# A change to a kernel

A Trainium2 kernel in Tile for eight cores. Each change is traced through the code before it is run; then its result is given, and at the end why.

## The inputs

From the reference program:

~~~python
kernel_name = 'mk_adaln_d1_jaxref_r8_0d29f3'
_drawn_inputs = setup_float32
def setup_float32(seed: int=0):
    np.random.seed(seed)
    _w = jnp.asarray
    def _L0_attn_setup():
        import jax, jax.numpy as jnp
        import numpy as np
        EPS = 1.1920929e-07
        def _rms(x):
            return x * jax.lax.rsqrt(jnp.mean(x * x, axis=-1, keepdims=True) + EPS)
        key = jax.random.key(0)
        k0, k1, k2, k3 = jax.random.split(key, 4)
        B, S, D, DFF = (4, 256, 256, 1024)
        x = jax.random.normal(k0, (B, S, D), dtype=jnp.float32)
        w_qkv = jax.random.normal(k1, (3 * D, D), dtype=jnp.float32) * 0.02
        w_swiglu = jax.random.normal(k2, (2 * DFF, D), dtype=jnp.float32) * 0.02
        w_out = jax.random.normal(k3, (D, DFF), dtype=jnp.float32) * 0.02
        return {'x': x, 'w_qkv': w_qkv, 'w_swiglu': w_swiglu, 'w_out': w_out}
    _L0_attn_in = _L0_attn_setup()
    def _L0_ffn_setup():
        import jax, jax.numpy as jnp
        import numpy as np
        DIM_IN = 256
        DIM_HIDDEN = 1024
        key = jax.random.key(0)
        k_x, k_g, k_u, k_d = jax.random.split(key, 4)
        s_in = 1.0 / np.sqrt(DIM_IN)
        s_hid = 1.0 / np.sqrt(DIM_HIDDEN)
        x = jax.random.normal(k_x, (4, 256, DIM_IN), dtype=jnp.float32)
        w_gate = jax.random.uniform(k_g, (DIM_HIDDEN, DIM_IN), jnp.float32, -s_in, s_in)
        w_up = jax.random.uniform(k_u, (DIM_HIDDEN, DIM_IN), jnp.float32, -s_in, s_in)
        w_down = jax.random.uniform(k_d, (DIM_IN, DIM_HIDDEN), jnp.float32, -s_hid, s_hid)
        return {'x': x, 'w_gate': w_gate, 'w_up': w_up, 'w_down': w_down}
    _L0_ffn_in = _L0_ffn_setup()
    _L0_c = _w((lambda *s: np.random.randn(*s).astype(np.float32) * 0.05)(1, 256))
    _L0_wmod = _w((lambda *s: np.random.randn(*s).astype(np.float32) * 0.05)(256, 6 * 256) * 256 ** (-0.5))
    _d = {'L0_attn_x': _L0_attn_in['x'], 'L0_attn_w_qkv': _L0_attn_in['w_qkv'], 'L0_attn_w_swiglu': _L0_attn_in['w_swiglu'], 'L0_attn_w_out': _L0_attn_in['w_out'], 'L0_ffn_w_gate': _L0_ffn_in['w_gate'], 'L0_ffn_w_up': _L0_ffn_in['w_up'], 'L0_ffn_w_down': _L0_ffn_in['w_down'], 'L0_c': _L0_c, 'L0_wmod': _L0_wmod}
    _x0 = _d['L0_attn_x']
    _d['L0_attn_x'] = jax.random.normal(jax.random.fold_in(jax.random.key(0), 1), (1, 2048, 256), dtype=_x0.dtype)
    del _x0
    return _d
def setup_float32(seed=0):
    import zlib
    import numpy as np
    out = dict(_drawn_inputs(seed))
    spreads = {}
    factors = {'L0_attn_w_qkv': 8.0,
     'L0_attn_w_swiglu': 8.0,
     'L0_attn_w_out': 8.0,
     'L0_ffn_w_gate': 8.0,
     'L0_ffn_w_up': 8.0,
     'L0_ffn_w_down': 8.0}
    for name, (base, spread) in spreads.items():
        noise = np.random.default_rng([zlib.crc32(name.encode()), seed]).standard_normal(out[name].shape)
        drawn = base * np.exp(spread * noise) if base else spread * noise
        out[name] = jnp.asarray(drawn.astype(out[name].dtype))
    for name, factor in factors.items():
        out[name] = (out[name] * factor).astype(out[name].dtype)
    return out
def setup_inputs():
    return {k: jnp.asarray(v).astype(jnp.bfloat16) for k, v in setup_float32(0).items()}
~~~

## The kernel

This version passes the check below.

~~~python
import concourse.bass as bass
from concourse import mybir
from concourse.libnrt import PhysicalAddress, logical_to_physical_core_id
from concourse.kernels.custom_comms.operand import get_peer_info
F32 = mybir.dt.float32
BF = mybir.dt.bfloat16
ALU = mybir.AluOpType
AF = mybir.ActivationFunctionType
ET = mybir.EngineType
CORES = 8
P = 128
D = 256
H = 1024
RMS_EPS = 1.1920929e-07
QK_SCALE = 4096.0
EPS2 = QK_SCALE * QK_SCALE * RMS_EPS
LN_EPS = 1e-05
GROUP = [list(range(CORES))]
ALL = ("core_a", "core_b", "hbm")
PIECES = ((0, 1, 8), (1, 1, 4), (1, 4, 8))
def input_shard_spec():
    return {
        "L0_attn_x": (None, ALL, None),
        "L0_attn_w_swiglu": (ALL, None),
        "L0_attn_w_out": (None, ALL),
        "L0_ffn_w_gate": (ALL, None),
        "L0_ffn_w_up": (ALL, None),
        "L0_ffn_w_down": (None, ALL),
    }
def _to_rank0(arm):
    base = arm.logical - arm.logical % CORES
    at = lambda r: PhysicalAddress.from_phys(
        logical_to_physical_core_id(base + r, arm.node_id_4) % 128, node_id=arm.node_id_4
    )
    return arm.logical % CORES, at
def kernel(tc, ins, outs):
    nc = tc.nc
    pe, act, dve, pool, sp = nc.tensor, nc.scalar, nc.vector, nc.gpsimd, nc.sync
    x_d = ins["L0_attn_x"]
    out = outs[0]
    with (
        tc.sbuf_pool(name="sb", bufs=1) as sb,
        tc.psum_pool(name="ps", bufs=1) as ps,
        tc.manual_schedule(engines={ET.PE, ET.Activation, ET.DVE}),
    ):
        def S(name, shape, dt=F32):
            return sb.tile(shape, dt, name=name)
        def B(i, name, shape, dt=F32):
            return ps.tile(list(shape), dt, name=name, tag=f"b{i}", bufs=1)
        x = S("x", [P, 2, D], BF)
        c_sb = S("c_sb", [P, 2], BF)
        wqkv = S("wqkv", [P, 6, D], BF)
        wqkv_v = ins["L0_attn_w_qkv"].rearrange("(c p) d -> p c d", p=P)
        wmod_v = ins["L0_wmod"].rearrange("(p k) (s c) -> p k s c", k=2, s=6)
        wmod_a = S("wmod_a", [P, 2, 2, D], BF)
        wmod_g = S("wmod_g", [P, 2, 2, D], BF)
        wmod_b = S("wmod_b", [P, 2, 2, D], BF)
        wsw = S("wsw", [P, 2, D], BF)
        wsh = S("wsh", [P, 4, D], BF)
        sp.dma_start(out=x[:], in_=x_d[0].rearrange("(t p) d -> p t d", p=P))
        act.dma_start(out=c_sb[:], in_=ins["L0_c"][0].rearrange("(p k) -> p k", k=2))
        act.preload_act_table_set("natural_log_exp_and_others")
        sp.dma_start(out=wqkv[:, 2:6], in_=wqkv_v[:, 2:6])
        sp.dma_start(out=wmod_a[:], in_=wmod_v[:, :, 0:2])
        sp.dma_start(out=wsw[:], in_=ins["L0_attn_w_swiglu"].rearrange("(i p) d -> p i d", p=P))
        sp.dma_start(out=wqkv[:, 0:2], in_=wqkv_v[:, 0:2])
        sp.dma_start(out=wmod_g[:], in_=wmod_v[:, :, 2:6:3])
        for i, w in ((0, "attn_w_out"), (3, "ffn_w_down")):
            sp.dma_start(
                out=wsh[:, i, :].rearrange("p (k f) -> p k f", k=2),
                in_=ins[f"L0_{w}"].rearrange("(k p) f -> p k f", k=2),
            )
        sp.dma_start(out=wsh[:, 1, :], in_=ins["L0_ffn_w_gate"][:, :])
        sp.dma_start(out=wsh[:, 2, :], in_=ins["L0_ffn_w_up"][:, :])
        ones = S("ones", [P, P], BF)
        dve.memset(ones[:], 1.0)
        warm_rhs = S("warm_rhs", [P, 512], BF)
        dve.memset(warm_rhs[:], 0.0)
        ident = S("ident", [P, P], BF)
        pool.affine_select(
            out=ident[:], in_=ones[:], pattern=[[-1, P]], compare_op=ALU.is_equal, fill=0.0, base=0, channel_multiplier=1
        )
        rs2 = EPS2**-0.5
        one = S("one", [P, 1])
        pool.memset(one[:], rs2)
        eps_ln = S("eps_ln", [P, 1])
        pool.memset(eps_ln[:], LN_EPS)
        neg_half = S("neg_half", [P, 2])
        pool.memset(neg_half[:], -0.5)
        tri = S("tri", [P, 2 * P], BF)
        pool.affine_select(
            out=tri[:, 0:P], in_=ones[:], pattern=[[1, P]], compare_op=ALU.is_ge, fill=0.0, base=0, channel_multiplier=-1
        )
        pool.memset(tri[:, P : 2 * P], 1.0)
        plus_a = S("plus_a", [P, 4])
        pool.memset(plus_a[:, 0:2], 0.0)
        pool.memset(plus_a[:, 2:4], 1.0)
        allt = S("allt", [P, CORES, 4])
        ones8 = S("ones8", [P, CORES, CORES])
        pool.memset(ones8[:], 1.0)
        below = S("below", [P, CORES, CORES])
        pool.affine_select(
            out=below[:],
            in_=ones8[:],
            pattern=[[1, CORES], [-1, CORES]],
            compare_op=ALU.is_gt,
            fill=0.0,
            base=0,
            channel_multiplier=0,
        )
        pid = pool.partition_id()
        before = S("before", [P, 1, CORES])
        pool.tensor_copy(before[:], below[:, bass.ds(pid, 1), :])
        warm_ps = B(6, "warm_ps", [P, 512])
        def warm(n, cols=512, dst=None):
            for _ in range(n):
                pe.matmul(
                    (warm_ps if dst is None else dst)[:, 0:cols],
                    lhsT=ones[:],
                    rhs=warm_rhs[:, 0:cols],
                    start=True,
                    stop=True,
                )
        def copy(eng, o, i, scale=1.0):
            if eng is dve:
                dve.tensor_copy(o, i)
            else:
                act.activation(o, i, AF.Copy, scale=scale)
        def mod_cols(m, w, sc):
            for i in range(4):
                for k in range(2):
                    pe.matmul(
                        m[:, i : i + 1],
                        lhsT=w[:, k, i // 2, (i % 2) * P : (i % 2 + 1) * P],
                        rhs=sc[:, k : k + 1],
                        start=k == 0,
                        stop=k == 1,
                    )
        warm(6)
        warm(1, 256)
        st = [S(f"st{t}", [P, 6]) for t in range(2)]
        mv = [S(f"mv{t}", [P, 2]) for t in range(2)]
        lnv = [S(f"lnv{t}", [P, 1]) for t in range(2)]
        rstd = [S(f"rstd{t}", [P, 1]) for t in range(2)]
        xn = [S(f"xn{t}", [P, D], BF) for t in range(2)]
        cc_ = S("cc_", [P, 2])
        th = S("th", [P, 2])
        sc1 = S("sc1", [P, 2])
        sc2 = S("sc2", [P, 2])
        sc = S("sc", [P, 2], BF)
        def xnorm(t):
            dve.tensor_scalar(xn[t][:], x[:, t, :], mv[t][:, 0:1], rstd[t][:], ALU.subtract, ALU.mult)
        dve.bn_stats(st[0][:], x[:, 0, :])
        dve.tensor_scalar(cc_[:], c_sb[:], -80.0, None, ALU.max)
        dve.bn_aggr(mv[0][:], st[0][:])
        dve.bn_stats(st[1][:], x[:, 1, :])
        dve.bn_aggr(mv[1][:], st[1][:])
        act.activation(th[:], cc_[:], AF.Exp, scale=-1.0)
        for t in range(2):
            act.activation(lnv[t][:], mv[t][:, 1:2], AF.Ln, bias=eps_ln[:])
            act.activation(rstd[t][:], lnv[t][:], AF.Exp, scale=-0.5)
        dve.tensor_scalar(sc1[:], th[:], 1.0, None, ALU.add)
        dve.reciprocal(sc2[:], sc1[:])
        xnorm(0)
        dve.tensor_tensor(sc[:], sc2[:], c_sb[:], ALU.mult)
        xnorm(1)
        wqkvT = S("wqkvT", [P, 2, 3 * D], BF)
        def w_T(bank, c0):
            w_ps = B(bank, f"w_ps{c0}", [P, 2, 2, P], BF)
            for k in range(2):
                for c in range(2):
                    pe.transpose(w_ps[:, k, c, :], wqkv[:, c0 + c, k * P : (k + 1) * P], ident[:])
            return w_ps
        def wT_copy(eng, w_ps, c0, scale=1.0):
            copy(
                eng,
                wqkvT[:, :, c0 * P : (c0 + 2) * P],
                w_ps[:].rearrange("p k c m -> p k (c m)"),
                scale,
            )
        wk_ps = w_T(0, 2)
        wT_copy(act, wk_ps, 2, QK_SCALE)
        xT0_ps = B(2, "xT0_ps", [P, 2 * P], BF)
        xT1_ps = [B((3, 6)[t], f"xT1_ps{t}", [P, P], BF) for t in range(2)]
        m_ps = B(7, "m_ps", [P, 4])
        for t in range(2):
            for j in range(2):
                pe.transpose(xT1_ps[t][:] if j else xT0_ps[:, t * P : (t + 1) * P], xn[t][:, j * P : (j + 1) * P], ident[:])
            if t == 0:
                mod_cols(m_ps, wmod_a, sc)
        wv_ps = w_T(1, 4)
        mod_a = S("mod_a", [P, 4])
        dve.tensor_tensor(mod_a[:], m_ps[:], plus_a[:], ALU.add)
        hT0 = S("hT0", [P, 2 * P], BF)
        hT1 = [S(f"hT1{t}", [P, P], BF) for t in range(2)]
        hT = lambda t, j: hT1[t][:] if j else hT0[:, t * P : (t + 1) * P]
        act.activation(hT1[0][:], xT1_ps[0][:], AF.Identity, scale=mod_a[:, 3:4], bias=mod_a[:, 1:2])
        dve.tensor_scalar(hT0[:], xT0_ps[:], mod_a[:, 2:3], mod_a[:, 0:1], ALU.mult, ALU.add)
        dve.tensor_scalar(hT1[1][:], xT1_ps[1][:], mod_a[:, 3:4], mod_a[:, 1:2], ALU.mult, ALU.add)
        wT_copy(act, wv_ps, 4)
        sw_ps = B(5, "sw_ps", [P, 4, P], BF)
        for i in range(2):
            for k in range(2):
                pe.transpose(sw_ps[:, 2 * i + k, :], wsw[:, i, k * P : (k + 1) * P], ident[:])
        sw = S("sw", [P, 4, P], BF)
        copy(dve, sw[:].rearrange("p c m -> p (c m)"), sw_ps[:].rearrange("p c m -> p (c m)"))
        swall = S("swall", [P, CORES, 4, P], BF)
        woall = S("woall", [P, CORES, 2, P], BF)
        wall = S("wall", [P, CORES, 6, P], BF)
        recv = [S(f"recv{i}", [P, CORES - 1, D], BF) for i in range(2)]
        cc_cm = tc.collective(
            replica_groups=GROUP,
            shared_outs=[allt[:], swall[:], woall[:], wall[:], recv[0][:], recv[1][:]],
            sems=4 + len(PIECES),
        )
        cc = cc_cm.__enter__()
        inc_s = cc.remote_dma_broadcast_einops(swall[:], sw[:], remote_sem=cc.sems[2], repeat="R p c f -> S p R c f")
        kk = [B((4, 6)[t], f"kk{t}", [P, D]) for t in range(2)]
        vv = B(3, "vv", [P, 2, D])
        def proj(dst, t, lo):
            for j in range(2):
                pe.matmul(
                    dst,
                    lhsT=hT(t, j),
                    rhs=wqkvT[:, j, lo : lo + D],
                    start=j == 0,
                    stop=j == 1,
                )
        gram = [B((7, 2)[t], f"gram{t}", [P, P]) for t in range(2)]
        for t in range(2):
            proj(kk[t][:], t, D)
            for j in range(2):
                pe.matmul(gram[t][:], lhsT=hT(t, j), rhs=hT(t, j), start=j == 0, stop=j == 1)
        wq_ps = w_T(0, 0)
        for t in range(2):
            proj(vv[:, t, :], t, 2 * D)
        mg_ps = B(5, "mg_ps", [P, 4])
        mod_cols(mg_ps, wmod_g, sc)
        msq2 = S("msq2", [P, 2])
        msq = [msq2[:, t : t + 1] for t in range(2)]
        r2 = S("r2", [P, 2])
        r = [r2[:, t : t + 1] for t in range(2)]
        lo_ = [S(f"lo{t}", [P, 1]) for t in range(2)]
        rk = [S(f"rk{t}", [P, 1]) for t in range(2)]
        scr = S("scr", [P, D], BF)
        scr2 = S("scr2", [P, P], BF)
        ss = [S(f"ss{t}", [P, 1]) for t in range(4)]
        for t in range(2):
            act.activation(scr[:], kk[t][:], AF.Square, accum_out=ss[t][:])
        for t in range(2):
            dve.tensor_tensor_reduce(
                out=scr2[:],
                in0=gram[t][:],
                in1=ident[:],
                scale=EPS2 / D,
                scalar=EPS2 * RMS_EPS,
                op0=ALU.mult,
                op1=ALU.add,
                accum_out=msq[t],
            )
        pool.tensor_tensor(r2[:], msq2[:], neg_half[:], ALU.pow)
        def rms_scale(t, dst, ln, ssq):
            return (
                lambda: act.activation(ln[:], ssq[:], AF.Ln, scale=1.0 / D, bias=msq[t]),
                lambda: act.activation(dst[:], ln[:], AF.Exp, scale=-0.5),
            )
        def rms_scales(dst, ln, ssq):
            for step in range(2):
                for t in range(2):
                    rms_scale(t, dst[t], ln[t], ssq[t])[step]()
        rms_scales(rk, lo_, ss[0:2])
        vr = [S(f"vr{t}", [P, D], BF) for t in range(2)]
        def vr_(t):
            dve.tensor_scalar(vr[t][:], vv[:, t, :], r[t], None, ALU.mult)
        dve.tensor_scalar(
            wqkvT[:, :, 0:D].rearrange("p k (c m) -> p k c m", c=2), wq_ps[:], -QK_SCALE, None, ALU.mult
        )
        vr_(0)
        mg = S("mg", [P, 4])
        dve.tensor_copy(mg[:], mg_ps[:])
        vr_(1)
        sgn = S("sgn", [P, 4])
        gabs = S("gabs", [P, 4])
        gate = S("gate", [P, 4])
        pool.tensor_scalar(sgn[:], mg[:], 0.0, -0.5, ALU.is_ge, ALU.add)
        pool.tensor_tensor(gabs[:], sgn[:], mg[:], ALU.mult)
        pool.tensor_scalar(gabs[:], gabs[:], 0.125, 4.0, ALU.max, ALU.mult)
        pool.tensor_tensor(gate[:], gabs[:], sgn[:], ALU.mult)
        dg = {0: S("dga", [P, 2, P], BF), 3: S("dgb", [P, 2, P], BF)}
        def diag(i, k):
            dve.tensor_scalar(dg[i][:, k, :], ident[:], gate[:, i // 3 * 2 + k : i // 3 * 2 + k + 1], None, ALU.mult)
        q_ps = B(1, "q_ps", [P, 2, D])
        for t in range(2):
            proj(q_ps[:, t, :], t, 0)
        vw = [S(f"vw{t}", [P, 2 * D], BF) for t in range(2)]
        tot = S("tot", [P, 4])
        for t in range(2):
            act.activation(vw[t][:, D : 2 * D], kk[t][:], AF.Exp, scale=rk[t][:])
            dve.tensor_tensor(vw[t][:, 0:D], vr[t][:], vw[t][:, D : 2 * D], ALU.mult)
        gu_ps = B(0, "gu_ps", [P, 4, P], BF)
        for i in range(2):
            for k in range(2):
                pe.transpose(gu_ps[:, 2 * i + k, :], wsh[:, 1 + i, k * P : (k + 1) * P], ident[:])
        shf = S("shf", [P, 6, P], BF)
        tw_ps = B(7, "tw_ps", [P, 2])
        tv_ps = B(2, "tv_ps", [P, 2])
        for dst, lo in ((tw_ps, D), (tv_ps, 0)):
            for j in range(2):
                f = slice(lo + j * P, lo + (j + 1) * P)
                for t in range(2):
                    pe.matmul(dst[:, j : j + 1], lhsT=vw[t][:, f], rhs=ones[:, 0:1], start=t == 0, stop=t == 1)
        cw = B(4, "cw", [P, 2, 2 * P])
        ckv = B(5, "ckv", [P, 2, 2 * P])
        def cumsum(dst, lo):
            for j in range(2):
                f = slice(lo + j * P, lo + (j + 1) * P)
                pe.matmul(dst[:, j, 0:P], lhsT=vw[0][:, f], rhs=tri[:, 0:P], start=True, stop=True)
                pe.matmul(dst[:, j, P : 2 * P], lhsT=vw[0][:, f], rhs=tri[:, P : 2 * P], start=True, stop=False)
                pe.matmul(dst[:, j, P : 2 * P], lhsT=vw[1][:, f], rhs=tri[:, 0:P], start=False, stop=True)
        def gu_copy(i):
            copy(
                dve,
                shf[:, 2 * i : 2 * i + 2].rearrange("p c m -> p (c m)"),
                gu_ps[:, 2 * i : 2 * i + 2].rearrange("p c m -> p (c m)"),
            )
        cumsum(cw, D)
        cumsum(ckv, 0)
        dve.tensor_copy(tot[:, 2:4], tw_ps[:])
        gu_copy(0)
        dve.tensor_copy(tot[:, 0:2], tv_ps[:])
        dve.memset(wmod_b[0:1, 0, 0, 0:1], 0.0)
        sp.dma_start(out=wmod_b[:], in_=wmod_v[:, :, 3:5])
        diag(0, 0)
        diag(0, 1)
        gu_copy(1)
        diag(3, 0)
        diag(3, 1)
        inc = cc.remote_dma_broadcast_einops(allt[:], tot[:], remote_sem=cc.sems[0], repeat="R p f -> S p R f")
        cc.wait_inc(cc.sems[0], inc, acquire=[allt[:]])
        cc.wait_inc(cc.sems[2], inc_s, acquire=[swall[:]])
        e = S("e", [P, 2, D], BF)
        lq = [S(f"lq{t}", [P, 1]) for t in range(2)]
        rq = [S(f"rq{t}", [P, 1]) for t in range(2)]
        def sq(t):
            act.activation(scr[:], q_ps[:, t, :], AF.Square, accum_out=ss[2 + t][:])
        lr = [rms_scale(t, rq[t], lq[t], ss[2 + t]) for t in range(2)]
        e_ps = [B((2, 6)[t], f"e_ps{t}", [P, 2, P], BF) for t in range(2)]
        def e_(t):
            act.activation(e[:, t, :], q_ps[:, t, :], AF.Exp, scale=rq[t][:])
        sq(0)
        lr[0][0]()
        sq(1)
        lr[0][1]()
        lr[1][0]()
        e_(0)
        lr[1][1]()
        e_(1)
        def e_T(t):
            for j in range(2):
                pe.transpose(e_ps[t][:, j, :], e[:, t, j * P : (j + 1) * P], ident[:])
        ope = [S(f"ope{t}", [P, 2, P], BF) for t in range(2)]
        def ope_(t):
            if t:
                act.activation(ope[t][:], e_ps[t][:], AF.Identity, scale=rs2, bias=one[:])
            else:
                dve.tensor_scalar(ope[t][:], e_ps[t][:], 1.0, rs2, ALU.add, ALU.mult)
        def sh_T(bank, i, dst, eng):
            sh_ps = B(bank, f"sh{i}", [P, 2, P])
            for k in range(2):
                pe.matmul(
                    sh_ps[:, k, :], lhsT=wsh[:, i, k * P : (k + 1) * P], rhs=dg[i][:, k, :], start=True, stop=True
                )
            copy(eng, dst.rearrange("p c m -> p (c m)"), sh_ps[:].rearrange("p c m -> p (c m)"))
        sho = S("sho", [P, 2, P], BF)
        sh_T(3, 0, sho[:], dve)
        e_T(0)
        ope_(0)
        sh_T(7, 3, shf[:, 4:6], act)
        e_T(1)
        inc_o = cc.remote_dma_broadcast_einops(woall[:], sho[:], remote_sem=cc.sems[3], repeat="R p c f -> S p R c f")
        inc_w = cc.remote_dma_broadcast_einops(wall[:], shf[:], remote_sem=cc.sems[1], repeat="R p c f -> S p R c f")
        o = {}
        def attn_x(t):
            o[t] = B((3, 7)[t], f"o{t}", [P, D])
            pe.matmul(o[t][:], lhsT=ident[:], rhs=x[:, t, :], start=True, stop=False)
            for j in range(2):
                pe.matmul(
                    o[t][:, j * P : (j + 1) * P],
                    lhsT=hT(t, j),
                    rhs=dg[0][:, j, :],
                    start=False,
                    stop=False,
                )
        attn_x(0)
        attn_x(1)
        mb_ps = B(2, "mb_ps", [P, 4])
        mod_cols(mb_ps, wmod_b, sc)
        den = S("den", [P, 2, 2 * P])
        lden = S("lden", [P, 2, 2 * P])
        rden = S("rden", [P, 2, 2 * P])
        yT = S("yT", [P, 2, 2 * P], BF)
        carry = S("carry", [P, 4])
        parts = S("parts", [P, 4, CORES])
        def carries(i):
            dve.tensor_tensor_reduce(
                out=parts[:, i, :],
                in0=allt[:, :, i],
                in1=before[:, 0, :],
                scale=1.0,
                scalar=1e-06 if i >= 2 else 0.0,
                op0=ALU.mult,
                op1=ALU.add,
                accum_out=carry[:, i : i + 1],
            )
        def den_(t):
            ts = slice(t * P, (t + 1) * P)
            for j in range(2):
                dve.scalar_tensor_tensor(
                    den[:, j, ts], cw[:, j, ts], carry[:, 2 + j : 3 + j], ope[t][:, j, :], ALU.add, ALU.mult
                )
        carries(2)
        carries(3)
        den_(0)
        ope_(1)
        carries(0)
        carries(1)
        den_(1)
        for j in range(2):
            act.activation(lden[:, j, 0:P], den[:, j, 0:P], AF.Ln)
        for j in range(2):
            act.activation(rden[:, j, 0:P], lden[:, j, 0:P], AF.Exp, scale=-1.0)
        act.activation(lden[:, :, P : 2 * P], den[:, :, P : 2 * P], AF.Ln)
        act.activation(rden[:, :, P : 2 * P], lden[:, :, P : 2 * P], AF.Exp, scale=-1.0)
        def y_(t):
            ts = slice(t * P, (t + 1) * P)
            for j in range(2):
                dve.scalar_tensor_tensor(
                    yT[:, j, ts], ckv[:, j, ts], carry[:, j : j + 1], rden[:, j, ts], ALU.add, ALU.mult
                )
        y_(0)
        mod_b = S("mod_b", [P, 4])
        dve.tensor_tensor(mod_b[:], mb_ps[:], plus_a[:], ALU.add)
        y_(1)
        silu_w = S("silu_w", [1, 1])
        act.activation(silu_w[:], rden[0:1, 1, 2 * P - 1 : 2 * P], AF.Silu)
        def mm_T(dst, wT, lo, n, inT, t):
            for c in range(n):
                for k in range(2):
                    pe.matmul(
                        dst[:, c, :], lhsT=wT(lo + c, k), rhs=inT[:, k, t * P : (t + 1) * P], start=k == 0, stop=k == 1
                    )
        def gate_half(bank, lo, hi, t, inT, gW, pieces=1):
            g_ps = B(bank, "g_ps", [P, hi - lo, P])
            mm_T(g_ps, gW, lo, hi - lo, inT, t)
            s = sb.tile([P, 4, P], BF, name="s", tag="s", bufs=4)
            n = (hi - lo) // pieces
            for i in range(0, hi - lo, n):
                act.activation(s[:, i : i + n, :], g_ps[:, i : i + n, :], AF.Silu)
            return s
        def up_half(a, bank, lo, hi, t, inT, uW, s):
            u_ps = B(bank, "u_ps", [P, hi - lo, P])
            mm_T(u_ps, uW, lo, hi - lo, inT, t)
            def mult(pieces=1):
                n = (hi - lo) // pieces
                for i in range(0, hi - lo, n):
                    dve.tensor_tensor(a[:, lo + i : lo + i + n, :], u_ps[:, i : i + n, :], s[:, i : i + n, :], ALU.mult)
            return mult
        def up_gate(a, lo, hi, t, banks, inT, gW, uW, late=False, pieces=1):
            s = gate_half(banks[0], lo, hi, t, inT, gW, pieces)
            mult = up_half(a, banks[1], lo, hi, t, inT, uW, s)
            if late:
                return mult
            mult(pieces)
        sg_w = lambda ch, k: swall[:, 4 + ch // 2, ch % 2 * 2 + k, :]
        su_w = lambda ch, k: swall[:, ch // 2, ch % 2 * 2 + k, :]
        fg_w = lambda ch, k: wall[:, ch, k, :]
        fu_w = lambda ch, k: wall[:, ch, 2 + k, :]
        A, Z = (0, 1), (2, 6)
        h2T = S("h2T", [P, 2, 2 * P], BF)
        a = [S(f"a{t}", [P, 8, P], BF) for t in range(2)]
        b = [S(f"b{t}", [P, 8, P], BF) for t in range(2)]
        res = [S(f"res{t}", [P, D], BF) for t in range(2)]
        x2 = [S(f"x2_{t}", [P, D]) for t in range(2)]
        xn2 = [S(f"xn2_{t}", [P, D], BF) for t in range(2)]
        d = {}
        def attn_mm(t, lo, hi):
            for ch in range(lo, hi):
                pe.matmul(o[t][:], lhsT=a[t][:, ch, :], rhs=woall[:, ch, :, :].rearrange("p k f -> p (k f)"), start=False, stop=ch == 7)
        def ln2_stats(t):
            st2 = S(f"st2_{t}", [P, 6])
            mv2 = S(f"mv2_{t}", [P, 2])
            dve.bn_stats(st2[:], o[t][:])
            dve.bn_aggr(mv2[:], st2[:])
            ve = S(f"ve_{t}", [P, 1])
            dve.tensor_scalar(ve[:], mv2[:, 1:2], LN_EPS, None, ALU.add)
            rs = S(f"rs_{t}", [P, 1])
            pool.tensor_tensor(rs[:], ve[:], neg_half[:, 0:1], ALU.pow)
            return mv2, rs
        def ln2_norm(t, mv2, rs):
            dve.tensor_scalar(xn2[t][:], x2[t][:], mv2[:, 0:1], rs[:], ALU.subtract, ALU.mult)
        x2_ps = {}
        def ln2_T(t, step):
            for j in range(2):
                if step == 0:
                    x2_ps[j] = B((4, 5)[j], f"x2_ps{t}{j}", [P, P], BF)
                    pe.transpose(x2_ps[j][:], xn2[t][:, j * P : (j + 1) * P], ident[:])
                    continue
                dst = h2T[:, j, t * P : (t + 1) * P]
                if j:
                    dve.tensor_scalar(dst, x2_ps[j][:], mod_b[:, 3:4], mod_b[:, 1:2], ALU.mult, ALU.add)
                else:
                    act.activation(dst, x2_ps[j][:], AF.Identity, scale=mod_b[:, 2:3], bias=mod_b[:, 0:1])
        def ffn_mm(t, lo, hi):
            if lo == 0:
                d[t] = B((3, 7)[t], f"d{t}", [P, D])
            for ch in range(lo, hi):
                pe.matmul(
                    d[t][:],
                    lhsT=b[t][:, ch, :],
                    rhs=wall[:, ch, 4:6, :].rearrange("p k f -> p (k f)"),
                    start=ch == 0,
                    stop=ch == 7,
                )
        up_gate(a[0], 0, 4, 0, A, yT, sg_w, su_w, pieces=2)
        up_gate(a[0], 4, 6, 0, Z, yT, sg_w, su_w)
        up_gate(a[0], 6, 8, 0, (4, 5), yT, sg_w, su_w)
        s10 = gate_half(0, 0, 4, 1, yT, sg_w)
        cc.wait_inc(cc.sems[3], inc_o, acquire=[woall[:]])
        attn_mm(0, 0, 4)
        attn_mm(0, 4, 6)
        attn_mm(0, 6, 8)
        l0 = ln2_stats(0)
        copy(act, x2[0][:], o[0][:])
        up_half(a[1], 1, 0, 4, 1, yT, su_w, s10)()
        s11 = gate_half(2, 4, 8, 1, yT, sg_w)
        m11 = up_half(a[1], 6, 4, 8, 1, yT, su_w, s11)
        ln2_norm(0, *l0)
        m11(2)
        attn_mm(1, 0, 4)
        ln2_T(0, 0)
        attn_mm(1, 4, 6)
        attn_mm(1, 6, 8)
        ln2_T(0, 1)
        l1 = ln2_stats(1)
        copy(act, x2[1][:], o[1][:])
        cc.wait_inc(cc.sems[1], inc_w, acquire=[wall[:]])
        up_gate(b[0], 0, 4, 0, A, h2T, fg_w, fu_w)
        ln2_norm(1, *l1)
        up_gate(b[0], 4, 8, 0, Z, h2T, fg_w, fu_w, late=True)(2)
        ffn_mm(0, 0, 4)
        ln2_T(1, 0)
        ffn_mm(0, 4, 6)
        ffn_mm(0, 6, 8)
        ln2_T(1, 1)
        dve.tensor_tensor(res[0][:], d[0][:], x2[0][:], ALU.add)
        up_gate(b[1], 0, 4, 1, A, h2T, fg_w, fu_w)
        up_gate(b[1], 4, 6, 1, Z, h2T, fg_w, fu_w)
        up_gate(b[1], 6, 8, 1, (4, 5), h2T, fg_w, fu_w)
        ffn_mm(1, 0, 4)
        ffn_mm(1, 4, 6)
        ffn_mm(1, 6, 8)
        dve.tensor_tensor(res[1][:], d[1][:], x2[1][:], ALU.add)
        out_v = out[0].rearrange("(r t p) d -> t p r d", t=2, p=P)
        for t in range(2):
            act.dma_start(out=out_v[t, :, 0, :], in_=res[t][:])
        for arm in tc.SwitchCoreId([ET.Pool, ET.SP], n=128):
            rank, at = _to_rank0(arm)
            if rank:
                peer = get_peer_info(arm.pa, at(0))
                for i, (t, lo, hi) in enumerate(PIECES):
                    if lo <= rank < hi:
                        cc.remote_dma(
                            recv[t][:, rank - 1, :],
                            res[t][:],
                            remote_sem=cc.sems[4 + i],
                            pid=peer.peer_pid,
                            routing_id=peer.peer_routing_id,
                            dma_engine_mask=peer.peer_dma_mask,
                        )
            else:
                for i, (t, lo, hi) in enumerate(PIECES):
                    n = sum(get_peer_info(at(q), arm.pa).peer_dma_mask.bit_count() for q in range(lo, hi))
                    cc.wait_inc(cc.sems[4 + i], n, acquire=[recv[t][:, lo - 1 : hi - 1]])
                    sp.dma_start(out=out_v[t, :, lo:hi, :], in_=recv[t][:, lo - 1 : hi - 1])
        cc_cm.__exit__(None, None, None)
~~~

## The check

Each version is built for the chip and then run in the instruction-level simulator with its race detector on. The run must end, and the outputs must be finite and agree with the reference within bounds. A version can fail by a data race, a semaphore race, a deadlock, NaN or inf, wrong values, a read of memory that it has not written, or a refusal by the build. The simulator fills memory that was never written with NaN and refuses most reads of bytes that still belong to an earlier tile. Tile gives a tile its slot at its first write; tiles of one tag take their slots in the order in which the code first writes them, while other ready work may be reordered; a deadlock over slots is found when the kernel is built.

## Change 1, to the kernel above

~~~diff
--- before.py
+++ after.py
@@ -87,11 +87,10 @@
         pool.memset(eps_ln[:], LN_EPS)
         neg_half = S("neg_half", [P, 2])
         pool.memset(neg_half[:], -0.5)
-        tri = S("tri", [P, 2 * P], BF)
+        tri = S("tri", [P, P], BF)
         pool.affine_select(
-            out=tri[:, 0:P], in_=ones[:], pattern=[[1, P]], compare_op=ALU.is_ge, fill=0.0, base=0, channel_multiplier=-1
+            out=tri[:], in_=ones[:], pattern=[[1, P]], compare_op=ALU.is_ge, fill=0.0, base=0, channel_multiplier=-1
         )
-        pool.memset(tri[:, P : 2 * P], 1.0)
         plus_a = S("plus_a", [P, 4])
         pool.memset(plus_a[:, 0:2], 0.0)
         pool.memset(plus_a[:, 2:4], 1.0)
@@ -236,6 +235,11 @@
             proj(vv[:, t, :], t, 2 * D)
         mg_ps = B(5, "mg_ps", [P, 4])
         mod_cols(mg_ps, wmod_g, sc)
+        gu_ps = B(7, "gu_ps", [P, 4, P], BF)
+        for i in range(2):
+            for k in range(2):
+                pe.transpose(gu_ps[:, 2 * i + k, :], wsh[:, 1 + i, k * P : (k + 1) * P], ident[:])
+        shf = S("shf", [P, 6, P], BF)
         msq2 = S("msq2", [P, 2])
         msq = [msq2[:, t : t + 1] for t in range(2)]
         r2 = S("r2", [P, 2])
@@ -258,7 +262,7 @@
                 op1=ALU.add,
                 accum_out=msq[t],
             )
-        pool.tensor_tensor(r2[:], msq2[:], neg_half[:], ALU.pow)
+            pool.tensor_tensor(r[t], msq[t], neg_half[:, 0:1], ALU.pow)
         def rms_scale(t, dst, ln, ssq):
             return (
                 lambda: act.activation(ln[:], ssq[:], AF.Ln, scale=1.0 / D, bias=msq[t]),
@@ -269,16 +273,20 @@
                 for t in range(2):
                     rms_scale(t, dst[t], ln[t], ssq[t])[step]()
         rms_scales(rk, lo_, ss[0:2])
-        vr = [S(f"vr{t}", [P, D], BF) for t in range(2)]
-        def vr_(t):
-            dve.tensor_scalar(vr[t][:], vv[:, t, :], r[t], None, ALU.mult)
-        dve.tensor_scalar(
-            wqkvT[:, :, 0:D].rearrange("p k (c m) -> p k c m", c=2), wq_ps[:], -QK_SCALE, None, ALU.mult
-        )
-        vr_(0)
+        tri_r = [S(f"tri_r{t}", [P, P], BF) for t in range(2)]
+        def tri_r_(t):
+            dve.tensor_scalar(tri_r[t][:], tri[:], r[t], None, ALU.mult)
+        tri_r_(0)
         mg = S("mg", [P, 4])
         dve.tensor_copy(mg[:], mg_ps[:])
-        vr_(1)
+        def gu_copy(i):
+            copy(
+                dve,
+                shf[:, 2 * i : 2 * i + 2].rearrange("p c m -> p (c m)"),
+                gu_ps[:, 2 * i : 2 * i + 2].rearrange("p c m -> p (c m)"),
+            )
+        gu_copy(0)
+        tri_r_(1)
         sgn = S("sgn", [P, 4])
         gabs = S("gabs", [P, 4])
         gate = S("gate", [P, 4])
@@ -292,47 +300,36 @@
         q_ps = B(1, "q_ps", [P, 2, D])
         for t in range(2):
             proj(q_ps[:, t, :], t, 0)
+        gu_copy(1)
         vw = [S(f"vw{t}", [P, 2 * D], BF) for t in range(2)]
         tot = S("tot", [P, 4])
         for t in range(2):
             act.activation(vw[t][:, D : 2 * D], kk[t][:], AF.Exp, scale=rk[t][:])
-            dve.tensor_tensor(vw[t][:, 0:D], vr[t][:], vw[t][:, D : 2 * D], ALU.mult)
-        gu_ps = B(0, "gu_ps", [P, 4, P], BF)
-        for i in range(2):
-            for k in range(2):
-                pe.transpose(gu_ps[:, 2 * i + k, :], wsh[:, 1 + i, k * P : (k + 1) * P], ident[:])
-        shf = S("shf", [P, 6, P], BF)
-        tw_ps = B(7, "tw_ps", [P, 2])
+            dve.tensor_tensor(vw[t][:, 0:D], vv[:, t, :], vw[t][:, D : 2 * D], ALU.mult)
+        tw_ps = B(0, "tw_ps", [P, 2])
         tv_ps = B(2, "tv_ps", [P, 2])
-        for dst, lo in ((tw_ps, D), (tv_ps, 0)):
+        r_col = lambda t: tri_r[t][:, P - 1 : P]
+        for dst, lo, one_of in ((tw_ps, D, lambda t: ones[:, 0:1]), (tv_ps, 0, r_col)):
             for j in range(2):
                 f = slice(lo + j * P, lo + (j + 1) * P)
                 for t in range(2):
-                    pe.matmul(dst[:, j : j + 1], lhsT=vw[t][:, f], rhs=ones[:, 0:1], start=t == 0, stop=t == 1)
+                    pe.matmul(dst[:, j : j + 1], lhsT=vw[t][:, f], rhs=one_of(t), start=t == 0, stop=t == 1)
         cw = B(4, "cw", [P, 2, 2 * P])
         ckv = B(5, "ckv", [P, 2, 2 * P])
-        def cumsum(dst, lo):
+        def cumsum(dst, lo, tris, row):
             for j in range(2):
                 f = slice(lo + j * P, lo + (j + 1) * P)
-                pe.matmul(dst[:, j, 0:P], lhsT=vw[0][:, f], rhs=tri[:, 0:P], start=True, stop=True)
-                pe.matmul(dst[:, j, P : 2 * P], lhsT=vw[0][:, f], rhs=tri[:, P : 2 * P], start=True, stop=False)
-                pe.matmul(dst[:, j, P : 2 * P], lhsT=vw[1][:, f], rhs=tri[:, 0:P], start=False, stop=True)
-        def gu_copy(i):
-            copy(
-                dve,
-                shf[:, 2 * i : 2 * i + 2].rearrange("p c m -> p (c m)"),
-                gu_ps[:, 2 * i : 2 * i + 2].rearrange("p c m -> p (c m)"),
-            )
-        cumsum(cw, D)
-        cumsum(ckv, 0)
+                pe.matmul(dst[:, j, 0:P], lhsT=vw[0][:, f], rhs=tris[0], start=True, stop=True)
+                pe.matmul(dst[:, j, P : 2 * P], lhsT=vw[0][:, f], rhs=row, start=True, stop=False)
+                pe.matmul(dst[:, j, P : 2 * P], lhsT=vw[1][:, f], rhs=tris[1], start=False, stop=True)
+        cumsum(cw, D, (tri[:], tri[:]), ones[:])
+        cumsum(ckv, 0, (tri_r[0][:], tri_r[1][:]), r_col(0).to_broadcast([P, P]))
         dve.tensor_copy(tot[:, 2:4], tw_ps[:])
-        gu_copy(0)
+        diag(0, 0)
         dve.tensor_copy(tot[:, 0:2], tv_ps[:])
         dve.memset(wmod_b[0:1, 0, 0, 0:1], 0.0)
         sp.dma_start(out=wmod_b[:], in_=wmod_v[:, :, 3:5])
-        diag(0, 0)
         diag(0, 1)
-        gu_copy(1)
         diag(3, 0)
         diag(3, 1)
         inc = cc.remote_dma_broadcast_einops(allt[:], tot[:], remote_sem=cc.sems[0], repeat="R p f -> S p R f")
~~~

### Trace

1. The diff, hunk by hunk.
 - Hunk 1: `tri` shrinks from [P, 2P] to [P, P]; the memset of its all-ones half goes.
 - Hunk 2: `gu_ps` moves from bank 0 to bank 7 and earlier on PE, after `mod_cols(mg_ps, ...)`; `shf` is declared there.
 - Hunk 3: one Pool pow over `r2[:]` becomes one per column, inside the loop over `t`.
 - Hunk 4: `vr` and `vr_` go; the `dve.tensor_scalar` from `wq_ps` into `wqkvT[:, :, 0:D]` goes; `tri_r[t] = tri * r[t]` and `gu_copy(0)` come in.
 - Hunk 5: `gu_copy(1)` moves; `vw[t][:, 0:D]` takes `vv` from PSUM; `tw_ps` moves from bank 7 to bank 0; totals and cumsums take `tri_r`, `r_col` and a broadcast row; `diag(0, 0)` moves.

2. Hunk 1. Does any read of `tri[:, P : 2 * P]` remain? The only reader was the second matmul in `cumsum`, now `rhs=row`, with `ones[:]` for `cw`. That is 128 columns of 1.0, the old values. The new fill writes all of `tri` with 1 where m - p >= 0. This closes.

3. Hunk 2, bank 7. The tag b7 order of first writes is now `m_ps`, `gram0`, `gu_ps`, `sh3`, `o1` and so on. `gram0` is read by `dve.tensor_tensor_reduce(... in0=gram[t][:] ...)` at t=0, which stands in the code after the `gu_ps` transposes. Does this make a cycle? A tile's release depends on all its accessors, so the first transpose must wait for that DVE reduction. The reduction needs `gram0` (PE, earlier), `ident` (Pool) and the DVE work before it: the `hT` writes and the `sw` copy. None needs a PE instruction from the `gu_ps` block or after. PE waits for DVE, and DVE waits only for earlier PE work, so there is no cycle.

4. The other side of bank 7: `sh_T(7, 3, ...)` takes it after `gu_ps`. The readers of `gu_ps` are `gu_copy(0)` and `gu_copy(1)`, both on DVE and both before that block. `gu_copy(1)` needs only the transposes. The source `wsh[:, 1]` and `wsh[:, 2]` come from SP DMAs near the top. The transposes have BF output and BF input, as before. This closes.

5. Bank 0: the order is `wk_ps`, `wq_ps`, `tw_ps`, then the `g_ps` tiles. `wq_ps` is written by four transposes in `w_T(0, 0)`. `tw_ps` may follow once the accessors of `wq_ps` are done; which accessors remain is taken up in step 7.

6. Hunk 3. At t=0 the Pool op reads `msq2[:, 0:1]` and writes `r2[:, 0:1]`; at t=1 it handles column 1. Each column of `msq2` is the `accum_out` of the reduction just above it. `neg_half[:, 0:1]` is -0.5. Pool touches SBUF only. The result r = msq^-0.5 per column is unchanged.

7. Hunk 4, the removed block. The deleted lines were `dve.tensor_scalar(wqkvT[:, :, 0:D].rearrange(...), wq_ps[:], -QK_SCALE, None, ALU.mult)`. Who else writes columns 0 to 255 of `wqkvT`? The writers of the tile are:
 - `wT_copy(act, wk_ps, 2, QK_SCALE)`: columns 2P to 4P, that is 256 to 511.
 - `wT_copy(act, wv_ps, 4)`: columns 4P to 6P, that is 512 to 767.
 - the deleted operation: columns 0 to 255.
 No added line names `wqkvT` or reads `wq_ps`. The hunk offsets are consistent (-1, then +5, giving +4 at hunks 3 and 4; hunk 4 adds 4, giving +8 at hunk 5), so no unseen hunk sits between. `wq_ps` is now written and never read.

8. Is the region still read? Hunk 5 keeps, as context, `q_ps = B(1, "q_ps", [P, 2, D])` and `proj(q_ps[:, t, :], t, 0)`. With lo=0, `proj` issues `rhs=wqkvT[:, j, lo : lo + D]`, so columns 0 to 255 for j=0 and j=1. First trip, t=0, j=0: `lhsT=hT(0, 0)`, `rhs=wqkvT[:, 0, 0:256]`. Nobody has written these bytes under that name or any other: the pool has `bufs=1` and the tile has its own name, so no earlier tile of the tag supplies data. All four matmuls (t=0,1; j=0,1) read them. This is a read of memory never written.

9. Could those reads be harmless? `q_ps` feeds `act.activation(scr[:], q_ps[:, t, :], AF.Square, accum_out=...)`, then `rq`, `e`, `ope`, `den`, `yT` and so the output. The unwritten bytes hold NaN in the simulator, so every row of `q_ps` would be NaN if the reads were not refused. Nothing masks it; the effect would reach the result on every core.

10. Hunk 4, `tri_r`. `tri_r[t]` is [P, P] BF, written by DVE from `tri` and the SBUF column `r[t]`. At t=0 and t=1 both are written before the `tv_ps` matmuls. The value is tri[p, m] * r[p], and column P-1 is r[p] on all p, since m=127 >= p. This closes.

11. Hunk 5, the products. `vw[t][:, 0:D]` = `vv` * exp(k): one PSUM input and one SBUF input, within the Trainium skill's limit of one PSUM tensor input for a VectorE instruction. For `ckv`, contracting with `tri_r` over p restores r[p]. The second half takes r of block 0 on every column through `r_col(0).to_broadcast([P, P])`, then adds block 1 with `tri_r[1]`. The algebra equals the old cumsum. The totals use `r_col(t)` for v and ones for w, which is also equal. A zero-step moving operand is a source repeated along the free dimension; the Trainium skill does not say it is illegal for TensorE.

12. Accumulation in `ckv`: the order start=True, start=True, start=False within each j is as before. The second half's pair is adjacent, so no other start intervenes.

13. Weighing. Bank moves, the Pool split and the `tri_r` algebra hold. The certain fault is the removed only writer of `wqkvT[:, :, 0:D]`, met at the first q projection on every schedule. NaN downstream would be its consequence only if the read were not refused. The forecast is a refused or flagged read of never-written memory, with NaN in the run as the alternative name for the same fault.

Verdict before the run: it reads memory that it has not written, or goes out of bounds (chance of passing: 3 in 100).

### Result

The version read memory that it had not written, or went out of bounds.

~~~text
concourse.bass_interp.WorkerFailure: Worker process crashed during simulation: 1 (exit code 1), 2 (exit code 1), 3 (exit code 1), 4 (exit code 1), 5 (exit code 1), 6 (exit code 1), 7 (exit code 1), 8 (exit code 1)
Worker 1 raised RuntimeError: Attempt to read data for sbuf tensor wqkvT_186 (id: 41) accessed memory that's uninitialized
(The other workers' errors are in this exception's `raised`, and on stderr.)
~~~

## Trying a fix

Steps 7 and 8 found this fault. Worker 1's `wqkvT_186` (id: 41) is their `wqkvT`; the message gives no columns, so columns 0 to 255, step 8's, are likely. The write scaled by `-QK_SCALE` returns at its old place, ahead of `tri_r_(0)`.

~~~diff
--- before.py
+++ after.py
@@ -274,4 +274,7 @@
                     rms_scale(t, dst[t], ln[t], ssq[t])[step]()
         rms_scales(rk, lo_, ss[0:2])
+        dve.tensor_scalar(
+            wqkvT[:, :, 0:D].rearrange("p k (c m) -> p k c m", c=2), wq_ps[:], -QK_SCALE, None, ALU.mult
+        )
         tri_r = [S(f"tri_r{t}", [P, P], BF) for t in range(2)]
         def tri_r_(t):
~~~

All 256 q columns are written for both `k` before the four q matmuls. The copy needs only the earlier `w_T(0, 0)` transposes, and `tw_ps` takes bank 0 after it, so no cycle arises. No SBUF tile is added. The remaining risk is a fault that the first one hid: the stride-zero `rhs` from `to_broadcast`, or bf16 rounding of `tri_r`. Both look sound, so a pass is likely. Chance of passing: 88 in 100.

The patched version passed the check.

The pass confirms that the restored write cures the fault: the scaled query weights exist before the q projection reads them, and `wq_ps` has a reader again. The write must follow the `w_T(0, 0)` transposes, and both the q matmuls and the first write of `tw_ps` in bank 0 must follow it. Of the change, it takes back only the deletion of this write. The bank moves, the Pool split and the `tri_r` products ran together, so no run tested any of them alone. The patched version was not run on a chip.

## Why change 1 failed

The rule comes from the check: the bytes that a matmul reads must be written before it reads them, and the simulator treats a matmul's read of bytes never written as a fault. Each column range of `wqkvT` has one writer, so no other write could stand in for the deleted one. Before the change, the `dve.tensor_scalar` from `wq_ps` stood ahead of `vr_(0)` and protected the four q matmuls, which wait for the write of their `rhs`.

On a chip the result would be wrong too (not run): the code leaves the query projection multiplying by whatever SBUF held, so the attention queries would not come from `w_qkv`.

The trace in hindsight. The forecast was right, by the right cause. Step 7 decided it by listing the writers of `wqkvT` by column, and step 8 found the surviving read. Both hold when recounted: writers cover 256 to 511 and 512 to 767, and the q projection makes four matmuls (two t, two j).

Step 11 left the zero-step `to_broadcast` operand open. The patched version keeps that operand and passed, which settles it for the build and simulator only. The same pass is consistent with the bank moves of steps 3 to 5 and the `tri_r` algebra of steps 10 and 11, though it tested none of them alone.

To carry over. When a change deletes a block to replace one quantity, list every tile each deleted line wrote and, by column range, check that each surviving read still has a writer; here a weight copy sat between the lines being replaced.
